# A change to a kernel

A Trainium2 kernel in raw Bass. Each change is traced through the code before it is run; then its result is given, and at the end why.

## The inputs

From the reference program:

~~~python
kernel_name = 'mk_sandwich_d1_jaxref_r8_b0f2b5'
~~~

The reference program's inputs, by name, type and shape:

~~~text
L0_attn_x: float32 [8, 256, 256]
L0_attn_Wq: float32 [256, 256]
L0_attn_Wk: float32 [256, 64]
L0_attn_Wv: float32 [256, 64]
L0_attn_Wo: float32 [256, 256]
L0_attn_b_out: float32 [256]
L0_ffn_w_router: float32 [8, 256]
L0_ffn_wg: float32 [8, 640, 256]
L0_ffn_wu: float32 [8, 640, 256]
L0_ffn_wd: float32 [8, 256, 640]
L0_ffn_sg: float32 [2, 640, 256]
L0_ffn_su: float32 [2, 640, 256]
L0_ffn_sd: float32 [2, 256, 640]
~~~

## The kernel

This version passes the check below. Parts that the changes do not touch are left out, as marked.

~~~python
from contextlib import ExitStack
import concourse.bass as bass
from concourse import mybir
F32 = mybir.dt.float32
F32R = mybir.dt.float32r
BF16 = mybir.dt.bfloat16
U32 = mybir.dt.uint32
ALU = mybir.AluOpType
ACT = mybir.ActivationFunctionType
AXX = mybir.AxisListType.X
P = 128
NB = 8
NT = 16
NG = 8
# ... lines 15 to 23 left out
DENSE = TG * IC
CHUNKS = [(0, c % IC, 1) for c in range(DENSE)]
for k in range(NK):
    CHUNKS += [(k + 1, m, 1) for m in range(IC)] if UNITS[k][1] == 2 else [(k + 1, 0, 2), (k + 1, 2, 2), (k + 1, 4, 1)]
LAST = len(CHUNKS)
CHUNKS += [(NK + 1, c % IC, 1) for c in range(DENSE)]
NC = len(CHUNKS)
AHEAD = 20000
PIECES = ((0, 2), (2, 4), (4, 5))
EPS = 1e-5
# ... lines 34 to 42 stand in the diff
JOIN = 64
# ... lines 44 to 55 stand in the diff
ORDER = "x a 2 b d l s1 s0 m0 s2 w m1 v t V m2 m3 s3 T W"
PICKS = ((0, 14), (14, 2))
TAILS = (3, 2, 1, 2, 2, 3, 1, 1, 3, 3, 1, 2, 1, 3)
RANK, TOKEN, ROWS0 = 11, 17, 19.0
PICK = {3: [(0, 0)], 4: [(0, 1)], 5: [(0, 2), (0, 3), (0, 4)], 6: [(0, 5), (0, 6)], 7: [(0, 7), (0, 8)], 8: [(0, 9), (1, 0), (1,
        1)], 9: [(1, 2), (1, 3), (1, 4), (1, 5), (1, 6), (1, 7), (1, 8), (1, 9)]}
CHOOSE = {9: [0], 10: [1, 2, 3, 4, 5, 6, 7, 8], 12: [9, 10, 11, 12], 13: [13, 14], 14: [15], 15: [16, 17, 18, 19],
          17: [20, 21], 18: [22]}
def sequence(c):
    return CHUNKS[c][0]
# ... lines 66 to 75 left out
def splits():
# ... lines 77 to 82 left out
    for q in range(1, NK + 2):
        for m in range(IC):
            use = first.get((q, m), LAST + m)
            w = max([n for n in range(min(use, LAST)) if at[n] <= at[min(use, LAST)] - AHEAD] + [DENSE - 2])
            if q == 1:
                w = DENSE - 2 if m < 2 else DENSE - 1
            elif q == 2:
                w = DENSE + m
            elif q == 3:
                w = DENSE + IC + m // 2
            elif q == NK + 1:
                w = LAST - IC + m
# ... lines 95 to 100 stand in the diff
    for n in range(64):
        ahead.setdefault(n - min(LEAD, LEAD + n // 2), []).append(n)
    halves, turns, turned, pairs, divided = [], [], [], [], []
    soon = [t for t, at in STATS]
    def sides(n):
        for t, at in STATS:
            if n == at:
                out.extend((("f_stats", t), ("f_dev", t)))
        for b in range(NB):
# ... lines 110 to 115 stand in the diff
                            out.append((what, 2 * b + T))
                            if out[-1] == ("f_dev", 1):
                                out.append(("mean", 0))
    def step(n):
        firsts = ahead.get(n, [])
        for o in ORDER.split():
            if o == "2" and 0 <= n < 64:
                out.append(("pass2", n))
            if o == "x" and 0 <= n < 64:
                out.append(("exp", n))
# ... lines 126 to 231 left out
def banks(stages):
    use, after, lates, pair, count, ring, crossed = {}, {}, {}, {}, [0] * 8, [3, 4, 5, 6], 0
    for s in stages:
        if s[0] == "ring":
            ring = list(s[1])
        elif s[0] in ("mean", "f_qkv", "early", "late", "turn", "back", "b_turn", "b_out", "b_turn2", "b_route"):
# ... lines 238 to 259 left out
        elif s[0] in ("rank", "token", "xt", "cross"):
# ... lines 261 to 271 left out
        self.eng, self.known = eng, {}
    def wait_ge(self, sem, value):
        if value > self.known.get(sem, 0):
            self.eng.wait_ge(sem, value)
            self.known[sem] = value
def build(nc, x, xt, wqkv, wo, bout, wr, wsh, wa, wb, wc, rope, cf32, cbf, crf, out):
    ctx = ExitStack()
    with ctx:
# ... lines 280 to 329 left out
        QC = ab("QC", [P, 2, 32, 64], BF16)
        KC = ab("KC", [P, 2, NG, 2, 64], BF16)
        WQ = ab("WQ", [P, 2, 384], F32)
        ROPE = ab("ROPE", [P, 2, 16], F32)
        mean = ab("mean", [P, P], F32)
        RQ = ab("RQ", [P, 2, 384], F32)
        RA = ab("RA", [P, 2, 320], F32)
        RB = ab("RB", [P, 2, 320], F32)
        RR = ab("RR", [P, 2, 320], F32)
        RT = ab("RT", [P, 2, 320], F32)
        QT = ab("QT", [P, 3, 16, 256], BF16)
        KT = ab("KT", [P, 3, NG, 256], BF16)
        VZ = ab("VZ", [P, 4, 2, 4, 96], F32)
# ... lines 343 to 406 left out
        d_x = [sem(f"d_x{b}") for b in range(NB)]
        d_q, d_k = ([sem(f"d_{n}{T}") for T in range(2)] for n in "qk")
        d_nm = [sem(f"d_nm{a}") for a in range(2)]
        d_cf, d_wq, d_rp, d_cb, d_wo, d_bo, d_wr, d_cr, d_out = (
            sem(n) for n in ("d_cf", "d_wq", "d_rp", "d_cb", "d_wo", "d_bo", "d_wr", "d_cr", "d_out"))
# ... lines 412 to 418 left out
        zero, bare = sem("zero"), sem("bare")
        wo_s, wo_c, d_b3 = sem("wo_s"), sem("wo_c"), sem("d_b3")
        f_st, f_mv, f_ve, f_rs = (sem(n) for n in ("f_st", "f_mv", "f_ve", "f_rs"))
        d_xt = [sem(f"d_xt{b}") for b in range(NB)]
# ... lines 423 to 425 left out
        c_st, c_mv, c_ve, c_rs, c_x2, c_xh, c_nb = (sem(n) for n in ("c_st", "c_mv", "c_ve", "c_rs", "c_x2", "c_xh", "c_nb"))
        o_st, o_mv, o_ve, o_rs, o_n, o_y = (sem(n) for n in ("o_st", "o_mv", "o_ve", "o_rs", "o_n", "o_y"))
        r_a, r_r = sem("r_a"), sem("r_r")
        q_1, q_2, q_3, q_4 = (sem(f"q_{k}") for k in range(1, 5))
        k_1, k_2, k_3, k_4, k_5 = (sem(f"k_{k}") for k in range(1, 6))
        v_1 = sem("v_1")
        n_0, n_1, n_2, n_3 = (sem(f"n_{k}") for k in range(4))
        right0, top0, laid, n_m, scored, expd, pv, sums, zeroed, ev = (sem(n) for n in ("right0", "top0", "laid", "n_m", "scored", "expd", "pv", "sums", "zeroed", "ev"))
        wrs, w_hi, w_lo, h_hi, h_lo, dn, rt, x_hi, ymix = (
            sem(n) for n in ("wrs", "w_hi", "w_lo", "h_hi", "h_lo", "dn", "rt", "x_hi", "ymix"))
# ... lines 436 to 449 stand in the diff
            n = wide_of(c)
            if narrow(c):
                o = src[:, 0:2 * n].rearrange("p (i m f) -> p i m f", m=2, f=128)
                return o[:, :, 0, :], o[:, :, 1, :]
            return src[:, 0:n], src[:, 512 - n:512]
        def raw_of(q):
            return (q + 1) % 2 if q else 0
        def gathered(k):
            return 16 * sum(UNITS[j][1] for j in range(k % 2, k + 1, 2))
        def mixed(e, c):
# ... lines 460 to 462 left out
        def lowered(e, c):
            if c >= 0 and narrow(c):
                read(e, ("cross", c))
            elif c >= 0:
                e.wait_ge(h_lo, sum(not narrow(k) for k in range(c + 1)))
        def turned_in(e, i):
            e.wait_ge(d_q[i % 2], 16 * (i // 2 + 1))
            e.wait_ge(d_k[i % 2], 16 * (i // 2 + 1))
        def read(e, key):
            if key in use:
                b, k = use[key]
                e.wait_ge(free[b], k)
# ... lines 475 to 480 left out
        def _(eng):
# ... lines 482 to 494 left out
            def side(n, a, lo, hi):
                return KT[64 * a:64 * a + 64, n // 8 % 3, n % 8, lo:hi]
            def heads(n, a, lo, hi):
                g = n % 8
                return QT[64 * a:64 * a + 64, n // 8 % 3, 2 * g:2 * g + 2, lo:hi]
# ... lines 500 to 504 left out
            def corners(o, a, m):
                own = slice(64 * a, 64 * a + 64)
                lo = 64 * (a ^ m)
                mm(o[:, :, lo:lo + 64], (ident, other)[m][own, :], upper[own, :].unsqueeze(1).broadcast_to([64, 2, 64]), m == 0, False)
# ... lines 509 to 554 left out
            def weigh(n):
# ... lines 556 to 558 left out
                e.wait_ge(v_1, 2 * b + 2)
# ... lines 560 to 562 left out
                for kb in range(2):
                    for r in range(4):
# ... lines 565 to 568 left out
                        t = mm(o, VZ[:, b % 4, kb, g // 2, 32 * m:32 * m + 32], PF[:, n % 3, at:at + n_q],
                               m + kb == 0, m == 1 and kb == 1)
                t.then_inc(pv, 1)
            def up(c):
# ... lines 573 to 577 left out
                if dense(c):
                    tg = (c if c < DENSE else c - LAST) // IC
                    for t in range(4):
                        read(e, ("b_turn2", 4 * tg + t))
# ... lines 582 to 593 left out
                read(e, ("xt", q - 1))
# ... lines 595 to 624 left out
            def down(c, tiles=None):
# ... lines 626 to 630 left out
                for k in range(parts) if tiles is None else tiles:
# ... lines 632 to 639 left out
                    for m, (l, r) in enumerate(((HH, hi), (HH, lo), (HL, hi))):
# ... lines 641 to 645 left out
            def ranks():
# ... lines 647 to 651 left out
                for t in range(NT - 1):
                    mm(bank(c, 8 * t + 8, 128).rearrange("p (t e) -> p t e", e=8), CR[:, 128:256],
                       SELB[:, t, :].unsqueeze(1).broadcast_to([P, NT - 1 - t, NE]), False)
# ... lines 655 to 676 left out
            for s in stages:
                what, i = s[0], s[1]
                if what == "mean":
                    e.wait_ge(zero, 1)
# ... lines 681 to 686 left out
                elif what == "f_qkv":
                    e.wait_ge(centred, 1)
                    read(e, ("mean", 0))
# ... lines 690 to 694 left out
                    else:
                        e.wait_ge(wq_l, 2)
                        e.wait_ge(xt_l, i - SPLIT + 1)
                        for k in range(2):
                            for m, (a, w) in enumerate(((0, 0), (0, 1), (1, 0))):
# ... lines 700 to 723 left out
                elif what == "b_turn":
                    for k in range(4):
                        read(e, ("back", 4 * (i // 2) + k))
                    half_turn(s, CTX[:, i // 2 % 2, i % 2, :], identf)
                elif what == "b_out":
                    read(e, ("b_turn", i))
# ... lines 730 to 740 left out
                elif what == "b_route":
                    read(e, ("b_turn2", i))
# ... lines 743 to 770 left out
        def _(eng):
            e = Waits(eng)
            eng.dma_start(WQ[:, :, :], wqkv.rearrange("(k p) n -> p k n", p=P)).then_inc(d_wq, 16)
            def copy(o, i):
                return eng.activation(o, i, ACT.Copy)
            e.wait_ge(zero, 1)
            copy(YC[:, 0, 0:1], mean[:, 0:1])
            for s in stages:
                what, i = s[0], s[1]
                made_by = {"f_taken": "f_qkv", "turned": "turn",
                           "b_turned": "b_turn", "b_taken": "b_out", "b_high": "b_turn2", "b_kept": "b_route", "xt": "xt"}.get(what)
                if made_by:
                    c, k = use[made_by, i]
                if what == "f_taken":
                    made(e, ("f_qkv", i))
                    e.wait_ge(f_rs, i + 1)
                    e.wait_ge(r_a, i - 1)
                    e.wait_ge(v_1, i - 1)
                    eng.activation(RQ[:, i % 2, :], bank(c, 0, 384), ACT.Copy, scale=RS[:, i:i + 1]).then_inc(free[c], 1)
                elif what == "cut":
                    e.wait_ge(centred, 1)
                    read(e, ("mean", 0))
                    copy(WQX[:, 0, i, :], WQ[:, i, :]).then_inc(wq_h, 1)
                elif what == "f_split" and i >= SPLIT:
# ... lines 795 to 820 stand in the diff
                        e.wait_ge(d_nm[a], 16 * (i - 1))
                    copy(NMT[:, i % 2, :], bank(c, 0, 128).bitcast(BF16)[0:48, :]).then_inc(free[c], 1)
                elif what == "exp":
                    e.wait_ge(scored, 2 * i + 2)
                    e.wait_ge(pv, i - 2)
                    eng.activation(PF[:, i % 3, :], PS[:, 0:1536], ACT.Exp, scale=SCALE).then_inc(expd, 1)
                elif what == "weighed":
                    h = i
                    e.wait_ge(pv, 2 * h + 2)
                    made(e, ("back", h - 2))
                    copy(YC[:, h % 2, :], bank(7, 0, 256)).then_inc(ev, 1)
                elif what == "b_turned":
                    made(e, ("b_turn", i))
                    made(e, ("b_out", i - 2))
                    copy(CTT[:, i % 2, :], bank(c, 0, 256)).then_inc(free[c], 1)
                elif what == "b_taken":
# ... lines 837 to 839 left out
                    copy(YY[:, i % 2, :], bank(c, 0, 256)).then_inc(b_y, 1)
# ... lines 841 to 844 left out
                elif what == "b_high":
                    made(e, ("b_turn2", i))
                    copy(XH[:, :, 128 * i:128 * i + 128],
                         bank(c, 0, 256).rearrange("p (k t) -> p k t", k=2)).then_inc(c_xh, 1)
                elif what == "b_kept":
                    made(e, ("b_route", i))
                    copy(EW[:, i, :], bank(c, 0, 16)).then_inc(free[c], 1)
                elif what == "split":
# ... lines 853 to 857 left out
                    if q == 0:
                        turned_in(e, 15)
                        e.wait_ge(v_1, 16)
# ... lines 861 to 864 left out
                    copy(WH[q % 2][:, 768 * m:768 * m + 768], RAW[raw_of(q)][:, 768 * m:768 * m + 768]).then_inc(w_hi, 1)
# ... lines 866 to 872 left out
                elif what == "hh":
                    n = wide_of(i)
                    e.wait_ge(dn, i - 3)
                    if narrow(i):
                        made(e, ("cross", i))
                        copy(HH[:, i % 4, 0:n], bank(use["cross", i][0], 0, n)).then_inc(h_hi, 1)
                    else:
                        mixed(e, i)
                        copy(HH[:, i % 4, 0:n], HF[:, i % 2, 0:n]).then_inc(h_hi, 1)
                elif what == "xt":
# ... lines 883 to 886 left out
                    copy(XGH[:, i % 2, 0:n], bank(c, 0, n)).then_inc(x_hi, 1)
                elif what == "down" and not dense(i) and ends(i):
# ... lines 889 to 894 left out
                    copy(YO[:, q % 2, 0:n, :].rearrange("p q d -> p (q d)"), bank(b, 0, 256 * n)).then_inc(free[b], 1)
# ... lines 896 to 906 left out
        @block.vector
        def _(eng):
            e = Waits(eng)
            eng.memset(VZ[:, :, :, :, :], 0.0).then_inc(bare, 1)
            eng.memset(ones3[:, :], 0.0).then_inc(bare, 1)
            eng.memset(B3[:, :], 0.0).then_inc(bare, 1)
            e.wait_ge(bare, 1)
            eng.memset(VZ[:, :, :, :, :].rearrange("p b k a (m x) -> p (b k a m) x", x=48)[:, :, 8:9], 1.0).then_inc(bare, 1)
            e.wait_ge(bare, 2)
            eng.memset(ones3[0:3, :], 1.0).then_inc(bare, 1)
# ... lines 917 to 958 stand in the diff
                e.wait_ge(n_1, k // 4 - 1)
                if part == 0:
                    c = use["early", k][0]
                    made(e, ("early", k))
                    eng.tensor_reduce(o, bank(c).rearrange("p (h t) -> p h t", t=128), AXX, ALU.max, negate=True).then_inc(free[c], 1)
                else:
                    c = lates[k][0]
                    e.wait_ge(laid, 2 * k + 2)
                    eng.tensor_reduce(o.rearrange("p (j a) -> p a j", a=2), bank(c, 0, 1024).rearrange("p (a j t) -> p a j t", a=2, j=2),
                                      AXX, ALU.max, negate=True).then_inc(n_m, 1)
            def divide(k):
# ... lines 970 to 973 left out
                read(e, ("back", k - 1))
# ... lines 975 to 977 left out
                eng.tensor_tensor(CTX[:, b % 2, :, 64 * a:64 * a + 64].rearrange("p t (h d) -> p t h d", d=8), src[:, :, :, 0:8],
                                  RC[:, :, :].unsqueeze(3).broadcast_to([P, 2, 8, 8]), ALU.mult).then_inc(free[c], 1)
            def prepare(k):
                if k < 3:
# ... lines 982 to 987 left out
                    eng.tensor_scalar(src[:, :], src[:, :], MV[:, 48 + k, 0:1], None, ALU.subtract, ALU.bypass).then_inc(wo_c, 1)
                elif k == 3:
# ... lines 990 to 992 left out
                    eng.tensor_tensor(BR[:, 0, :], BO[0:1, :], BB[:, 0, :], ALU.subtract).then_inc(wo_c, 1)
                elif k == 4:
# ... lines 995 to 997 left out
                    eng.tensor_tensor(BB[:, 2, :], BR[:, 0, :], BB[:, 1, :], ALU.subtract).then_inc(wo_c, 1)
                elif k == 5:
# ... lines 1000 to 1003 left out
                    eng.tensor_tensor(WRX[:, :, 1, :], w, WRX[:, :, 0, :].bitcast(F32), ALU.subtract).then_inc(wrs, 1)
            def pick(part, k):
                t0, n = PICKS[part]
                sel = picked[part]
                w = slice(8 * t0, 8 * t0 + 8 * n)
                sg, s1, s2 = SG[:, 0, w], SG[:, 1, w], SG[:, 2, w]
                f = sg.rearrange("p (t e) -> p t e", e=8).unsqueeze(2).broadcast_to([P, n, 8, 8])
                m = sg.unsqueeze(2).broadcast_to([P, 8 * n, 8]).rearrange("p (t e) f -> p t e f", e=8)
                r = slice(64 * t0, 64 * t0 + 64 * n)
# ... lines 1013 to 1015 left out
                if k == 0:
                    for t in range(t0, t0 + n):
                        read(e, ("b_route", t))
                    t = eng.tensor_tensor(ES[:, t0:t0 + n, :], EW[:, t0:t0 + n, 0:8], EW[:, t0:t0 + n, 8:16], ALU.add)
                elif k == 2:
                    t = eng.tensor_scalar(s1, ES[:, t0:t0 + n, :].rearrange("p t e -> p (t e)"), 1.0, None, ALU.add, ALU.bypass)
# ... lines 1022 to 1027 left out
                elif k == 6:
                    t = eng.tensor_tensor(l.rearrange("p (t k) -> p t k", t=n), q.rearrange("p (t k) -> p t k", t=n),
                                          LT.unsqueeze(1).broadcast_to([P, n, 64]), ALU.mult)
                elif k == 7:
                    t = eng.tensor_tensor(q, g, l, ALU.add)
                elif k == 8:
                    t = eng.tensor_reduce(s1, q.rearrange("p (n f) -> p n f", f=8), AXX, ALU.add)
# ... lines 1035 to 1038 left out
            def places():
# ... lines 1040 to 1042 left out
                eng.scalar_tensor_tensor(out=CUM[:, :, :], in0=BASE[:, :, :], scalar=1.0 / 256, in1=NBK[:, :, :], op0=ALU.mult, op1=ALU.add).then_inc(lay, 1)
                eng.tensor_scalar(BACK1[:, 0, :], NBK[:, 0, :], 256.0, None, ALU.mult, ALU.bypass)
                eng.tensor_scalar(BACK1[:, 1, :], BASE[:, 1, :], 0.5, None, ALU.mult, ALU.bypass).then_inc(lay, 1)
                eng.tensor_tensor(SL[:, :, :], rank, BASE[:, 0, :].unsqueeze(1).broadcast_to([P, NT, NE]), ALU.add)
                e.wait_ge(lay, 3)
                eng.tensor_scalar(FST[:, 0:1], CUM[:, 0, 7:8], 2.0, float(SUB - NE), ALU.mult, ALU.max).then_inc(lay, 1)
                eng.tensor_tensor(EQ[:, :, :], rank, BACK1[:, 0, :].unsqueeze(1).broadcast_to([P, NT, NE]), ALU.is_ge).then_inc(free[c], 1)
                eng.scalar_tensor_tensor(out=BACK1[:, 2, :], in0=CUM[:, 0, :], scalar=-256.0, in1=BACK1[:, 1, :], op0=ALU.mult, op1=ALU.add).then_inc(lay, 1)
                e.wait_ge(lay, 4)
                eng.tensor_scalar(FST[:, 1:2], FST[:, 0:1], 128.0, None, ALU.mult, ALU.bypass).then_inc(lay, 1)
                e.wait_ge(lay, 6)
                eng.tensor_scalar(CUM[:, 1, :], CUM[:, 1, :], FST[:, 0:1], None, ALU.add, ALU.bypass)
                eng.tensor_scalar(BACK1[:, 1, :], BACK1[:, 2, :], FST[:, 1:2], None, ALU.add, ALU.bypass).then_inc(lay, 1)
                e.wait_ge(lay, 7)
                e.wait_ge(free[c], n)
                eng.tensor_tensor(EQ[:, :, :], EQ[:, :, :], BACK1[:, 1, :].unsqueeze(1).broadcast_to([P, NT, NE]), ALU.mult).then_inc(lay, 1)
                e.wait_ge(lay, 8)
                eng.tensor_tensor(SL[:, :, :], SL[:, :, :], EQ[:, :, :], ALU.add).then_inc(lay, 1)
                e.wait_ge(lay, 9)
                eng.tensor_tensor(SL[:, :, :], SL[:, :, :], SG[:, 2, :].rearrange(te, e=8), ALU.mult).then_inc(rt, 1)
            def choose(k):
# ... lines 1064 to 1070 left out
                if k == 0:
                    t = eng.tensor_tensor(SG[:, 1, :], sg, SG[:, 2, :], ALU.mult)
                elif k == 1:
                    t = eng.tensor_reduce(SM[:, 0, :], SG[:, 1, :].rearrange(te, e=8), AXX, ALU.add)
                elif k == 2:
                    t = eng.reciprocal(SM[:, 1, :], SM[:, 0, :])
                elif k == 3:
                    made(e, ("rank", 0))
                    b = use["rank", 0][0]
                    eng.tensor_tensor(CMB[:, :, :], SG[:, 1, :].rearrange(te, e=8),
                                      SM[:, 1, :].unsqueeze(2).broadcast_to([P, NT, 8]), ALU.mult)
                    t = eng.tensor_copy(CNT[:, :], bank(b, 128, 136))
                elif k == 4:
                    t = eng.tensor_tensor(C64[:, :, :, :], CNT[:, :].unsqueeze(1).unsqueeze(3).broadcast_to([P, 2, 8, 8]),
                                          k256.rearrange("p (w k) -> p w k", k=8).unsqueeze(2).broadcast_to([P, 2, 8, 8]), ALU.is_gt)
                elif k == 5:
                    eng.tensor_reduce(NBK[:, :, :], C64[:, :, :, :], AXX, ALU.add).then_inc(lay, 1)
                    e.wait_ge(lay, 1)
                    t = eng.tensor_tensor(NBK[:, 1, :], NBK[:, 1, :], NBK[:, 0, :], ALU.subtract)
                elif k == 6:
                    t = eng.tensor_tensor(C64[:, :, :, :], NBK[:, :, :].unsqueeze(2).broadcast_to([P, 2, 8, 8]),
                                          LT256.rearrange("p (e k) -> p e k", k=8).unsqueeze(1).broadcast_to([P, 2, 8, 8]), ALU.mult)
                elif k == 7:
                    t = eng.tensor_reduce(BASE[:, :, :], C64[:, :, :, :], AXX, ALU.add)
# ... lines 1095 to 1097 left out
                elif k == 9:
                    eng.tensor_reduce(SAB[:, 1, :], SL[:, :, :], AXX, ALU.max)
                    t = eng.tensor_reduce(SUMS[:, :], SL[:, :, :], AXX, ALU.add)
                elif k == 10:
                    eng.tensor_tensor(EQ[:, :, :], SL[:, :, :], SAB[:, 1, :].unsqueeze(2).broadcast_to([P, NT, NE]), ALU.is_equal)
                    t = eng.tensor_tensor(SAB[:, 0, :], SUMS[:, :], SAB[:, 1, :], ALU.subtract)
                elif k == 11:
                    t = eng.tensor_copy(SIDX[:, :], SAB[:, :, :].rearrange("p c t -> p (c t)"))
                elif k == 12:
# ... lines 1107 to 1111 left out
                    t = eng.tensor_tensor(E46[:, :, :], LOF[:, 1, :].unsqueeze(2).broadcast_to([P, 2 * NT, SUB]),
                                          iota[:, 0:SUB].unsqueeze(1).broadcast_to([P, 2 * NT, SUB]), ALU.is_equal)
                elif k in (14, 15, 16, 17):
                    w = slice(8 * (k - 14), 8 * (k - 14) + 8)
                    t = eng.tensor_tensor(ALO[:, w, :], LOF[:, 0, w].unsqueeze(2).broadcast_to([P, 8, P]),
                                          iota.unsqueeze(1).broadcast_to([P, 8, P]), ALU.is_equal)
                elif k == 18:
                    t = eng.tensor_tensor(OHV[:, :, 0, :], E46[:, :, :], tvec.unsqueeze(2).broadcast_to([P, 2 * NT, SUB]), ALU.mult)
                elif k == 19:
                    t = eng.tensor_scalar(OHV[:, :, 1, :], E46[:, :, :], pcol, None, ALU.mult, ALU.bypass)
                elif k == 13:
                    eng.tensor_tensor(GE[:, :, :, :], units.rearrange("p (w k) -> p w k", w=2).unsqueeze(3).broadcast_to([P, 2, NK, NE]),
                                      CUM[:, :, :].unsqueeze(2).broadcast_to([P, 2, NK, NE]), ALU.is_ge)
                    eng.tensor_tensor(EQ[:, :, :], EQ[:, :, :], CMB[:, :, :], ALU.mult).then_inc(rt, 1)
                    e.wait_ge(rt, 14)
                    eng.tensor_reduce(EB[:, :, :], GE[:, :, :, :], AXX, ALU.add).then_inc(rs_, 1)
                    e.wait_ge(rs_, 3)
                    eng.scalar_tensor_tensor(out=EB[:, 0, :], in0=EB[:, 0, :], scalar=NE - 0.5, in1=EB[:, 0, :], op0=ALU.is_lt, op1=ALU.mult).then_inc(rs_, 1)
                    e.wait_ge(rs_, 4)
                    eng.tensor_tensor(EB[:, 0, :], EB[:, 0, :], EB[:, 1, :], ALU.add).then_inc(rs_, 1)
                    e.wait_ge(rs_, 5)
                    eng.tensor_scalar(EB[:, 0, :], EB[:, 0, :], float(NE - 1), float(P), ALU.min, ALU.mult).then_inc(rs_, 1)
                    e.wait_ge(rs_, 6)
                    t = eng.tensor_scalar(WIDX[:, :], EB[:, 0, :], pcol, None, ALU.add, ALU.bypass)
                    t.then_inc(w_idx, 1)
                    return
                elif k == 20:
# ... lines 1139 to 1142 left out
                    t = eng.scalar_tensor_tensor(out=XIDX[:, :], in0=IDS[:, 0:SUB], scalar=float(P), in1=IDS[:, SUB:2 * SUB],
                                                 op0=ALU.mult, op1=ALU.add)
                elif k == 21:
                    eng.tensor_reduce(WAB[:, 1, :], EQ[:, :, :], AXX, ALU.add)
                    t = eng.tensor_tensor(CMB[:, :, :], CMB[:, :, :], EQ[:, :, :], ALU.subtract)
                elif k == 22:
                    t = eng.tensor_reduce(WAB[:, 0, :], CMB[:, :, :], AXX, ALU.add)
                t.then_inc(rt, 1)
            def up(c):
                n = wide_of(c)
                b, k = use["up", c, 1] if dense(c) else use["up", c]
                if dense(c):
                    read(e, ("up", c, 0))
# ... lines 1156 to 1163 left out
                eng.tensor_tensor(hf, ss, both(c, bank(b))[1], ALU.mult).then_inc(free[b], 1)
            def combine(c):
                tg = (c if c < DENSE else c - LAST) // IC
                e.wait_ge(dn, c + 1)
                for q in (2, 3, 0, 1) if c == DENSE - 1 else range(4):
# ... lines 1169 to 1173 left out
                    else:
                        e.wait_ge(ymix, 2 * i + 2)
                        t = eng.tensor_tensor(ACC[:, i, :], o, ACC[:, i, :], ALU.add)
                    if q % 2:
                        t.then_inc(free[b], 1)
            def mix(i):
# ... lines 1180 to 1184 left out
                for k in range(2):
                    e.wait_ge(ymix, 2 * i + k)
                    eng.scalar_tensor_tensor(out=ACC[:, i, :], in0=YG[:, i % (NT - 1), k, :], scalar=WAB[:, k, i:i + 1], in1=ACC[:, i, :],
                                             op0=ALU.mult, op1=ALU.add).then_inc(ymix, 1)
            for s in stages:
                what, i = s[0], s[1]
                if what == "mean":
                    c = use[s][0]
                    made(e, s)
                    for k in range(2):
                        eng.tensor_tensor(WQ[:, k, :], WQ[:, k, :], bank(c, 0, 384), ALU.subtract).then_inc((centred, free[c])[k], 1)
                elif what == "f_stats":
                    e.wait_ge(d_x[i // 2], 16)
                    eng.bn_stats(BN[:, i, :], X1[:, i, :]).then_inc(f_st, 1)
                elif what == "f_dev":
                    e.wait_ge(f_st, i + 1)
# ... lines 1201 to 1210 stand in the diff
                    fourth(i)
                elif what == "tops":
                    maxima(i, 0)
                elif what == "lates":
                    maxima(i, 1)
                elif what == "divide":
                    divide(i)
                elif what == "b_add":
                    e.wait_ge(b_rs, i + 1)
                    e.wait_ge(b_y, i + 1)
                    eng.scalar_tensor_tensor(out=X1[:, i, :], in0=YY[:, i % 2, :], scalar=RS[:, 16 + i:17 + i], in1=X1[:, i, :],
                                             op0=ALU.mult, op1=ALU.add).then_inc(b_x1, 1)
# ... lines 1223 to 1228 left out
                elif what == "b_low":
                    c, k = use["b_turn2", i]
                    e.wait_ge(c_xh, i + 1)
                    eng.tensor_tensor(XL[:, :, 128 * i:128 * i + 128], bank(c, 0, 256).rearrange("p (k t) -> p k t", k=2),
                                      XH[:, :, 128 * i:128 * i + 128].bitcast(F32), ALU.subtract).then_inc(free[c], 1)
                elif what == "prepare":
                    prepare(i)
                elif what == "split":
                    q, m = s[1], s[2]
                    c = slice(768 * m, 768 * m + 768)
                    e.wait_ge(w_hi, IC * q + m + 1)
                    eng.tensor_tensor(WL[q % 2][:, c], RAW[raw_of(q)][:, c], WH[q % 2][:, c].bitcast(F32), ALU.subtract).then_inc(w_lo, 1)
# ... lines 1241 to 1246 left out
                elif what == "hl":
                    n = wide_of(i)
                    e.wait_ge(h_hi, i + 1)
                    if narrow(i):
                        c = use["cross", i][0]
                        eng.tensor_tensor(HL[:, i % 4, 0:n], bank(c, 0, n), HH[:, i % 4, 0:n].bitcast(F32), ALU.subtract).then_inc(free[c], 1)
                    else:
                        eng.tensor_tensor(HL[:, i % 4, 0:n], HF[:, i % 2, 0:n], HH[:, i % 4, 0:n].bitcast(F32), ALU.subtract).then_inc(h_lo, 1)
                elif what == "xt":
# ... lines 1256 to 1258 left out
                    eng.tensor_tensor(XGL[:, i % 2, 0:n], bank(c, 0, n), XGH[:, i % 2, 0:n].bitcast(F32), ALU.subtract).then_inc(free[c], 1)
# ... lines 1260 to 1273 left out
                elif what == "last":
# ... lines 1275 to 1278 left out
                    eng.tensor_tensor(ACC[:, i, :], bank(b, 0, 256), ACC[:, i, :], ALU.add).then_inc(l_acc, 1)
# ... lines 1280 to 1283 left out
                    if i == NT - 1:
                        e.wait_ge(o_mv, i + 1)
                        eng.tensor_scalar(VE[:, i:i + 1], MV[:, i, 1:2], EPS, None, ALU.add, ALU.bypass).then_inc(l_ve, 1)
                elif what == "scale":
                    e.wait_ge(o_rs, i + 1)
                    eng.tensor_scalar(VE[:, i:i + 1], MV[:, i, 0:1], RS[:, i:i + 1], -1.0, ALU.mult, ALU.mult).then_inc(l_nb, 1)
                elif what == "finish":
# ... lines 1291 to 1293 left out
                    else:
                        e.wait_ge(l_n, i - LAST4 + 1)
                        eng.tensor_tensor(X1[:, i, :], X1[:, i, :], ACC[:, i, :], ALU.add).then_inc(o_z, 1)
        @block.gpsimd
        def _(eng):
            e = Waits(eng)
            eng.memset(mean[:, :], 1.0 / 256).then_inc(zero, 1)
            eng.memset(mhalf[:, :], -0.5)
            eng.memset(QC[:, :, :, 48:64], 0.0).then_inc(zero, 1)
            eng.memset(KC[:, :, :, :, 48:64], 0.0).then_inc(zero, 1)
            e.wait_ge(zero, 3)
            eng.memset(KC[:, :, :, :, 48:51], 1.0)
            e.wait_ge(d_cb, 16)
            for T in range(2):
                own = slice(51 + 3 * T, 54 + 3 * T)
                eng.tensor_copy(QC[:, T, :, own], CB[:, 320:323].unsqueeze(1).broadcast_to([P, 32, 3]))
                t = eng.tensor_copy(KC[:, T, :, :, own], CB[:, 323:326].unsqueeze(1).unsqueeze(2).broadcast_to([P, NG, 2, 3]))
            t.then_inc(zero, 1)
            def deviation(i, ve, rs, k):
                eng.tensor_scalar(VE[:, i:i + 1], MV[:, i, 1:2], EPS, None, ALU.add, ALU.bypass).then_inc(ve, 1)
                e.wait_ge(ve, k + 1)
                eng.tensor_tensor(RS[:, i:i + 1], VE[:, i:i + 1], mhalf[:, :], ALU.pow).then_inc(rs, 1)
            def neg(m, part):
# ... lines 1317 to 1319 left out
                if part == 0:
                    for k in range(4):
                        read(e, ("early", 4 * m + k))
# ... lines 1323 to 1325 left out
                elif part == 1:
                    e.wait_ge(n_0, m + 1)
                    eng.tensor_tensor(nr, src, nb[:, :, :, 0, :], ALU.subtract).then_inc(n_1, 1)
# ... lines 1329 to 1331 left out
                else:
                    e.wait_ge(n_2, m + 1)
                    eng.tensor_tensor(nb[:, :, :, 2, :], nr, nb[:, :, :, 1, :], ALU.subtract).then_inc(n_3, 1)
# ... lines 1335 to 1368 left out
            for s in stages:
# ... lines 1370 to 1373 left out
                    neg(i, s[2])
                elif what == "cut":
                    e.wait_ge(wq_h, i + 1)
                    eng.tensor_tensor(WQX[:, 1, i, :], WQ[:, i, :], WQX[:, 0, i, :].bitcast(F32), ALU.subtract).then_inc(wq_l, 1)
                elif what == "f_split" and i >= SPLIT:
                    part = slice(128 * i, 128 * i + 128)
                    made(e, ("f_qkv", i - 2))
                    e.wait_ge(xt_h, i - SPLIT + 1)
                    eng.tensor_tensor(XTX[:, i % 2, 1, :, :], XT[:, :, part], XTX[:, i % 2, 0, :, :].bitcast(F32), ALU.subtract).then_inc(xt_l, 1)
                elif what == "f_dev":
# ... lines 1384 to 1394 stand in the diff
                    e.wait_ge(b_ve, i + 1)
                    eng.tensor_tensor(RS[:, 16 + i:17 + i], VE[:, 16 + i:17 + i], mhalf[:, :], ALU.pow).then_inc(b_rs, 1)
                elif what == "b_dev2":
                    e.wait_ge(c_mv, i + 1)
                    deviation(32 + i, c_ve, c_rs, i)
                    e.wait_ge(c_rs, i + 1)
                    eng.tensor_scalar(BN[:, 16 + i, 1:2], MV[:, 32 + i, 0:1], RS[:, 32 + i:33 + i], -1.0, ALU.mult, ALU.mult).then_inc(c_nb, 1)
                elif s == ("choose", 13):
                    for k in range(3):
                        weights(1, k)
# ... lines 1405 to 1424 left out
                elif what == "finish" and i < LAST4:
                    e.wait_ge(o_n, i + 1)
                    eng.tensor_tensor(X1[:, i, :], X1[:, i, :], ACC[:, i, :], ALU.add).then_inc(o_y, 1)
        @block.sync
        def _(eng):
# ... lines 1430 to 1438 left out
            eng.dma_start(ROPE[:, :, :], rope).then_inc(d_rp, 16)
# ... lines 1440 to 1447 left out
                eng.dma_start(CF[:, :], cf32).then_inc(d_cf, 16)
                eng.dma_start(WO[:, :, :], wo.rearrange("(k p) n -> p k n", p=P)).then_inc(d_wo, 16)
                eng.dma_start(BO[:, :], bout).then_inc(d_bo, 16)
                eng.dma_start(WRF[:, :], wr).then_inc(d_wr, 16)
                eng.dma_start(CR[:, :].bitcast(mybir.dt.uint16), crf).then_inc(d_cr, 16)
            def shared(j, q, k):
                lo, hi = PIECES[k]
                if q:
                    e.wait_ge(w_lo, IC * (NK - 1) + hi)
                eng.dma_start(RAW[raw_of(q)][:, 768 * lo:768 * hi], wsh[j, :, 768 * lo:768 * hi]).then_inc(d_sh[k], 16)
# ... lines 1458 to 1475 stand in the diff
                elif what == "turned":
                    b, h = i // 2, i % 2
                    read(e, ("turn", i))
                    for a in range(2):
                        eng.dma_start(QT[64 * a + 48:64 * a + 51, b % 3, 8 * h:8 * h + 8, :],
                                      NMT[24 * a:24 * a + 24, i % 2, :]).then_inc(d_nm[a], 16)
                    if i == 0:
                        load_xt(3)
                        if 3 not in early:
# ... lines 1485 to 1538 left out
def kernel(L0_attn_x, L0_attn_Wq, L0_attn_Wk, L0_attn_Wv, L0_attn_Wo, L0_attn_b_out, L0_ffn_w_router,
# ... lines 1540 to 1551 left out
    data = {
# ... lines 1553 to 1556 left out
        "bout": np.broadcast_to(np.asarray(L0_attn_b_out)[None, :], (128, 256)),
# ... lines 1558 to 1577 left out
~~~

## The check

Each version is built for the chip and then run in the instruction-level simulator with its race detector on. The run must end, and the outputs must be finite and agree with the reference within bounds. A version can fail by a data race, a semaphore race, a deadlock, NaN or inf, wrong values, a read of memory that it has not written, or a refusal by the build. The simulator fills memory that was never written with NaN and refuses most reads of bytes that still belong to an earlier tile. The race detector takes semaphore waits and drains, with what follows from them, as order. Queue order serves between TensorE's matmuls and transposes, except in the row-tile case below; on another engine it does not order a compute instruction's write after an earlier compute instruction's read, whatever the distance. It also counts as data races, when nothing orders them, two engines on one PSUM bank and 32-partition quadrant, reads included; two matmuls from different row tiles of one tiling mode into one bank and quadrant; and two Pool instructions in which different Q7 cores both read or both write the same 16 partitions, the cores being counted from each operand's start partition. A wait on an engine's compute instruction covers its earlier compute instructions. Most reads of SBUF or PSUM bytes last written under another tensor's name are refused, padding included.

## Change 1, to the kernel above

~~~diff
--- before.py
+++ after.py
@@ -34,9 +34,8 @@
 LEAD = 7
 START = -24
 LAGS = (8, 12)
-LAG = 16
+LAG = 8
 EARLY = 55
-SOON = 16
 SHARED = 8
 SPLIT = 6
 WARM = {"mean": (12,), "f_qkv": (0, 0, 0, 34), "early": (14, 5, 4, 3, 3, 3, 3), "late": (6,)}
@@ -44,12 +43,9 @@
 LAST4 = NT - 4
 SCALE = 8 ** -0.5
 NEVER = -1e30
-FRONT = {"f_split": -88, "f_stats": -96, "f_dev": -93, "f_qkv": -78, "f_taken": -78, "f_rope": -74, "f_first": -69, "f_second": -67, "f_third":
-         -63, "q": -59, "k": -57, "k_first": -68, "k_third": -64, "f_fourth": -62, "k_twice": -61}
-FRONT0 = {"f_stats": -108, "f_dev": -111, "f_qkv": -87, "f_taken": -87, "f_rope": -83, "f_first": -81, "f_second": -80,
-          "f_third": -77, "q": -77, "k": -74, "k_first": -81, "k_third": -80, "f_fourth": -77, "k_twice": -73}
-FRONT1 = {"f_stats": -98, "f_dev": -95, "f_qkv": -77, "f_taken": -78, "f_rope": -78, "f_first": -78, "f_second": -71, "f_third":
-          -68, "q": -60, "k": -59, "k_first": -77, "k_third": -71, "f_fourth": -67, "k_twice": -66}
+FRONT = {'f_split': -88, 'f_stats': -96, 'f_dev': -93, 'f_qkv': -78, 'f_taken': -78, 'f_rope': -74, 'f_cross': -74, 'f_first': -69, 'f_second': -67, 'f_also': -67, 'f_third': -63, 'q': -59, 'k': -57, 'f_fourth': -62, 'k_twice': -61, 'q_first': -68, 'q_next': -68, 'k_first': -68, 'q_third': -64, 'q_last': -64, 'k_third': -64}
+FRONT0 = {'f_stats': -108, 'f_dev': -111, 'f_qkv': -87, 'f_taken': -87, 'f_rope': -83, 'f_cross': -83, 'f_first': -81, 'f_second': -80, 'f_also': -80, 'f_third': -77, 'q': -77, 'k': -74, 'f_fourth': -77, 'k_twice': -73, 'q_first': -81, 'q_next': -81, 'k_first': -81, 'q_third': -80, 'q_last': -80, 'k_third': -80}
+FRONT1 = {'f_stats': -98, 'f_dev': -95, 'f_qkv': -77, 'f_taken': -78, 'f_rope': -78, 'f_cross': -78, 'f_first': -78, 'f_second': -71, 'f_also': -71, 'f_third': -68, 'q': -60, 'k': -59, 'f_fourth': -67, 'k_twice': -66, 'q_first': -77, 'q_next': -77, 'k_first': -77, 'q_third': -71, 'q_last': -71, 'k_third': -71}
 BACK = {"b_turn": 46, "b_turned": 45, "b_out": 53, "b_taken": 54, "b_dev": 55, "b_add": 57, "b_stats2": 61, "b_dev2": 63,
         "b_norm2": 66, "b_turn2": 70, "b_high": 69, "b_low": 68, "b_route": 75, "b_kept": 73}
 STATS = ((4, -50), (5, -48), (6, -46), (7, -44), (8, -42), (9, -40))
@@ -95,6 +91,9 @@
             c = max(c, w, user(q - 2, m) + 1 if q > 1 else 0)
             out.setdefault(c, []).append((q, m))
     return out
+SINGLE = 1
+JOINED = ("f_rope", "f_cross", "f_first", "f_second", "f_also", "f_third", "f_fourth", "q_first", "q_next", "k_first", "q_third", "q_last",
+          "k_third", "k_twice", "q", "k")
 def plan():
     out = []
     ahead = {}
@@ -110,6 +109,8 @@
             for stages, lag in (((FRONT0, FRONT1)[b] if b < 2 else FRONT, LAGS[b] if b < 2 else LAG), (BACK, 16)):
                 for what, at in stages.items():
                     for T in range(2):
+                        if T == 0 and b >= SINGLE and what in JOINED:
+                            continue
                         if what in ("f_stats", "f_dev") and 2 * b + T in soon:
                             continue
                         if n == max(32 * b + at + lag * T, 4 * START):
@@ -436,14 +437,17 @@
         silu, rs_, w_idx, lay = sem("silu"), sem("slots"), sem("w_idx"), sem("lay")
         stages = plan()
         use, after, lates = banks(stages)
+        def tiles_of(i):
+            return range(0 if i >= 2 * SINGLE else i % 2, i % 2 + 1)
         def parts_of(i):
-            T = i % 2
-            r = RQ[:, T, :]
-            return (T, r, VZ[:, (i // 2) % 4, T, :, :].rearrange("p a (m x) -> p a m x", x=48), r[:, 320:384].rearrange("p (a m d) -> p a m d", m=2, d=8),
-                    RR[:, i % 2, :].rearrange("p (h d) -> p h d", d=8),
-                    RT[:, i % 2, :].rearrange("p (h d) -> p h d", d=8),
-                    QC[:, T, :, :].rearrange("p h (s d) -> p h s d", d=8),
-                    KC[:, T, :, :, :].rearrange("p h u (s d) -> p h u s d", d=8))
+            n = len(tiles_of(i))
+            t = slice(i % 2 + 1 - n, i % 2 + 1)
+            r = RQ[:, t, :]
+            return (n, t, r, VZ[:, (i // 2) % 4, t, :, :].rearrange("p t a (m x) -> p t (a m) x", x=48), r[:, :, 320:384].rearrange("p t (a d) -> p t a d", d=8),
+                    RR[:, t, :].rearrange("p t (h d) -> p t h d", d=8),
+                    RT[:, t, :].rearrange("p t (h d) -> p t h d", d=8),
+                    QC[:, t, :, :].rearrange("p t h (s d) -> p t h s d", d=8),
+                    KC[:, t, :, :, :].rearrange("p t h u (s d) -> p t h u s d", d=8))
         def dense(c):
             return not DENSE <= c < LAST
         def both(c, src):
@@ -795,26 +799,34 @@
                     e.wait_ge(d_xt[i // 2], 16)
                     made(e, ("f_qkv", i - 2))
                     copy(XTX[:, i % 2, 0, :, :], XT[:, :, 128 * i:128 * i + 128]).then_inc(xt_h, 1)
+                elif what in ("q_first", "q_next") and tiles_of(i)[0] <= i % 2 - (what == "q_next"):
+                    n, t, r, vb, v, R, Rt, Q, K = parts_of(i)
+                    m = n - 1 - (what == "q_next")
+                    e.wait_ge(r_r, i + 1)
+                    e.wait_ge(zero, 5)
+                    e.wait_ge(d_q[tiles_of(i)[m]], 16 * (i // 2))
+                    copy(Q[:, m, :, 0:3, :], R[:, m, 0:32, :].unsqueeze(2).broadcast_to([P, 32, 3, 8])).then_inc(q_1, 1)
                 elif what == "k_first":
-                    T, r, vb, v, R, Rt, Q, K = parts_of(i)
+                    n, t, r, vb, v, R, Rt, Q, K = parts_of(i)
                     e.wait_ge(r_r, i + 1)
-                    e.wait_ge(zero, 4)
-                    if i < SOON:
-                        e.wait_ge(d_q[T], 16 * (i // 2))
-                        copy(Q[:, :, 0:3, :], R[:, 0:32, :].unsqueeze(2).broadcast_to([P, 32, 3, 8])).then_inc(q_1, 1)
-                    e.wait_ge(d_k[T], 16 * (i // 2))
-                    copy(K[:, :, 0, 1:6:2, :], R[:, 32:40, :].unsqueeze(2).broadcast_to([P, 8, 3, 8])).then_inc(k_1, 1)
+                    e.wait_ge(zero, 5)
+                    for m, T in enumerate(tiles_of(i)):
+                        e.wait_ge(d_k[T], 16 * (i // 2))
+                        copy(K[:, m, :, 0, 1:6:2, :], R[:, m, 32:40, :].unsqueeze(2).broadcast_to([P, 8, 3, 8])).then_inc(k_1, 1)
+                elif what in ("q_third", "q_last") and tiles_of(i)[0] <= i % 2 - (what == "q_last"):
+                    n, t, r, vb, v, R, Rt, Q, K = parts_of(i)
+                    m = n - 1 - (what == "q_last")
+                    e.wait_ge(q_2, i + 1)
+                    copy(Q[:, m, :, 3:5, :], Rt[:, m, 0:32, :].unsqueeze(2).broadcast_to([P, 32, 2, 8])).then_inc(q_3, 1)
                 elif what == "k_third":
-                    T, r, vb, v, R, Rt, Q, K = parts_of(i)
-                    if i < SOON:
-                        e.wait_ge(q_2, i + 1)
-                        copy(Q[:, :, 3:5, :], Rt[:, 0:32, :].unsqueeze(2).broadcast_to([P, 32, 2, 8])).then_inc(q_3, 1)
+                    n, t, r, vb, v, R, Rt, Q, K = parts_of(i)
                     e.wait_ge(k_2, i + 1)
-                    copy(K[:, :, 0, 2:5:2, :], Rt[:, 32:40, :].unsqueeze(2).broadcast_to([P, 8, 2, 8])).then_inc(k_3, 1)
+                    for m in range(n):
+                        copy(K[:, m, :, 0, 2:5:2, :], Rt[:, m, 32:40, :].unsqueeze(2).broadcast_to([P, 8, 2, 8])).then_inc(k_3, 1)
                 elif what == "k_twice":
-                    T = i % 2
+                    n, t = parts_of(i)[0:2]
                     e.wait_ge(k_5, i + 1)
-                    copy(KC[:, T, :, 1, 0:48], KC[:, T, :, 0, 0:48]).then_inc(k_4, 1)
+                    copy(KC[:, t, :, 1, 0:48], KC[:, t, :, 0, 0:48]).then_inc(k_4, n)
                 elif what == "turned":
                     made(e, ("turn", i))
                     for a in range(2):
@@ -917,42 +929,44 @@
             def normed(o, src, i):
                 return eng.tensor_scalar(o, src, MV[:, i, 0:1], RS[:, i:i + 1], ALU.subtract, ALU.mult)
             def rope_part(i):
-                T, r, vb, v, R, Rt, Q, K = parts_of(i)
-                qk = r[:, 0:320].rearrange("p (h x d) -> p h x d", x=2, d=4)
-                C = ROPE[:, T, 0:8].unsqueeze(1).broadcast_to([P, 40, 8])
-                S = ROPE[:, T, 8:16].unsqueeze(1).broadcast_to([P, 40, 8]).rearrange("p h (x d) -> p h x d", d=4)
-                rb = RB[:, T, :].rearrange("p (h x d) -> p h x d", x=2, d=4)
-                read(e, ("f_qkv", i))
+                n, t, r, vb, v, R, Rt, Q, K = parts_of(i)
+                C = ROPE[:, t, 0:8].unsqueeze(2).broadcast_to([P, n, 40, 8])
+                for m in range(n):
+                    read(e, ("f_qkv", i - m))
                 e.wait_ge(d_rp, 16)
-                eng.tensor_tensor(RA[:, T, :].rearrange("p (h d) -> p h d", d=8), r[:, 0:320].rearrange("p (h d) -> p h d", d=8), C, ALU.mult)
-                eng.tensor_tensor(rb[:, :, 0, :], qk[:, :, 1, :], S[:, :, 0, :], ALU.mult)
-                eng.tensor_tensor(rb[:, :, 1, :], qk[:, :, 0, :], S[:, :, 1, :], ALU.mult).then_inc(r_a, 1)
+                eng.tensor_tensor(RA[:, t, :].rearrange("p t (h d) -> p t h d", d=8), r[:, :, 0:320].rearrange("p t (h d) -> p t h d", d=8), C, ALU.mult)
+            def cross_part(i):
+                n, t, r, vb, v, R, Rt, Q, K = parts_of(i)
+                qk = r[:, :, 0:320].rearrange("p t (h x d) -> p t h x d", x=2, d=4)
+                S = ROPE[:, t, 8:16].rearrange("p t (x d) -> p t x d", d=4)
+                rb = RB[:, t, :].rearrange("p t (h x d) -> p t h x d", x=2, d=4)
+                for m in range(n):
+                    read(e, ("f_qkv", i - m))
+                e.wait_ge(d_rp, 16)
+                for x in range(2):
+                    f = eng.tensor_tensor(rb[:, :, :, x, :], qk[:, :, :, 1 - x, :], S[:, :, x, :].unsqueeze(2).broadcast_to([P, n, 40, 4]), ALU.mult)
+                f.then_inc(r_a, n)
             def first(i):
-                T, r, vb, v, R, Rt, Q, K = parts_of(i)
+                n, t, r, vb, v, R, Rt, Q, K = parts_of(i)
                 e.wait_ge(r_a, i + 1)
-                eng.tensor_tensor(RR[:, T, :], RA[:, T, :], RB[:, T, :], ALU.add).then_inc(r_r, 1)
-                e.wait_ge(r_r, i + 1)
-                e.wait_ge(zero, 4)
-                if i >= SOON:
-                    e.wait_ge(d_q[T], 16 * (i // 2))
-                    eng.tensor_copy(Q[:, :, 0:3, :], R[:, 0:32, :].unsqueeze(2).broadcast_to([P, 32, 3, 8])).then_inc(q_1, 1)
+                eng.tensor_tensor(RR[:, t, :], RA[:, t, :], RB[:, t, :], ALU.add).then_inc(r_r, n)
             def second(i):
-                T, r, vb, v, R, Rt, Q, K = parts_of(i)
+                n, t, r, vb, v, R, Rt, Q, K = parts_of(i)
                 e.wait_ge(q_1, i + 1)
-                eng.tensor_tensor(Rt[:, 0:32, :], R[:, 0:32, :], Q[:, :, 0, :], ALU.subtract).then_inc(q_2, 1)
+                eng.tensor_tensor(Rt[:, :, 0:32, :], R[:, :, 0:32, :], Q[:, :, :, 0, :], ALU.subtract).then_inc(q_2, n)
+            def also(i):
+                n, t, r, vb, v, R, Rt, Q, K = parts_of(i)
                 e.wait_ge(k_1, i + 1)
-                eng.tensor_tensor(Rt[:, 32:40, :], R[:, 32:40, :], K[:, :, 0, 1, :], ALU.subtract).then_inc(k_2, 1)
+                eng.tensor_tensor(Rt[:, :, 32:40, :], R[:, :, 32:40, :], K[:, :, :, 0, 1, :], ALU.subtract).then_inc(k_2, n)
             def third(i):
-                T, r, vb, v, R, Rt, Q, K = parts_of(i)
+                n, t, r, vb, v, R, Rt, Q, K = parts_of(i)
                 e.wait_ge(q_2, i + 1)
-                if i >= SOON:
-                    eng.tensor_copy(Q[:, :, 3:5, :], Rt[:, 0:32, :].unsqueeze(2).broadcast_to([P, 32, 2, 8])).then_inc(q_3, 1)
                 e.wait_ge(q_3, i + 1)
-                eng.tensor_tensor(Q[:, :, 5, :], Rt[:, 0:32, :], Q[:, :, 3, :], ALU.subtract).then_inc(q_4, 1)
+                eng.tensor_tensor(Q[:, :, :, 5, :], Rt[:, :, 0:32, :], Q[:, :, :, 3, :], ALU.subtract).then_inc(q_4, n)
             def fourth(i):
-                T, r, vb, v, R, Rt, Q, K = parts_of(i)
+                n, t, r, vb, v, R, Rt, Q, K = parts_of(i)
                 e.wait_ge(k_3, i + 1)
-                eng.tensor_tensor(K[:, :, 0, 0, :], Rt[:, 32:40, :], K[:, :, 0, 2, :], ALU.subtract).then_inc(k_5, 1)
+                eng.tensor_tensor(K[:, :, :, 0, 0, :], Rt[:, :, 32:40, :], K[:, :, :, 0, 2, :], ALU.subtract).then_inc(k_5, n)
             def maxima(k, part):
                 h, q = k // 4 % 2, k % 4
                 o = NM[:, h, part, 4 * q:4 * q + 4]
@@ -1201,10 +1215,14 @@
                     eng.bn_aggr(MV[:, i, :], BN[:, i, :]).then_inc(f_mv, 1)
                 elif what == "f_rope":
                     rope_part(i)
+                elif what == "f_cross":
+                    cross_part(i)
                 elif what == "f_first":
                     first(i)
                 elif what == "f_second":
                     second(i)
+                elif what == "f_also":
+                    also(i)
                 elif what == "f_third":
                     third(i)
                 elif what == "f_fourth":
@@ -1384,11 +1402,12 @@
                     e.wait_ge(f_mv, i + 1)
                     deviation(i, f_ve, f_rs, i)
                 elif what == "f_rope":
-                    T, r, vb, v, R, Rt, Q, K = parts_of(i)
-                    read(e, ("f_qkv", i))
+                    n, t, r, vb, v, R, Rt, Q, K = parts_of(i)
+                    for m in range(n):
+                        read(e, ("f_qkv", i - m))
                     e.wait_ge(pv, 8 * (i // 2 - 3))
                     e.wait_ge(bare, 1)
-                    eng.tensor_copy(vb[:, :, :, 0:8], v).then_inc(v_1, 1)
+                    eng.tensor_copy(vb[:, :, :, 0:8], v).then_inc(v_1, n)
                 elif what == "b_dev":
                     read(e, ("b_out", i))
                     eng.tensor_scalar(VE[:, 16 + i:17 + i], BN[:, 16 + i, 0:1], 1.0 / 256, EPS, ALU.mult, ALU.add).then_inc(b_ve, 1)
@@ -1458,18 +1477,20 @@
             for s in stages:
                 what, i = s[0], s[1]
                 if what == "q":
-                    b, T = i // 2, i % 2
+                    b = i // 2
                     e.wait_ge(q_4, i + 1)
                     e.wait_ge(scored, 16 * (b - 2))
-                    eng.dma_start_transpose(QT[:, b % 3, :, 128 * T:128 * T + 128],
-                                            QC[:, T, :, :].rearrange("p h d -> p (h d)")).then_inc(d_q[T], 16)
+                    for T in tiles_of(i):
+                        eng.dma_start_transpose(QT[:, b % 3, :, 128 * T:128 * T + 128],
+                                                QC[:, T, :, :].rearrange("p h d -> p (h d)")).then_inc(d_q[T], 16)
                 elif what == "k":
-                    b, T = i // 2, i % 2
+                    b = i // 2
                     e.wait_ge(k_4, i + 1)
                     e.wait_ge(scored, 16 * (b - 2))
-                    eng.dma_start_transpose(KT[:, b % 3, :, 128 * T:128 * T + 128],
-                                            KC[:, T, :, :, :].rearrange("p n u d -> p (n u d)")).then_inc(d_k[T], 16)
-                    if T and b < NB - 2 and b != 1:
+                    for T in tiles_of(i):
+                        eng.dma_start_transpose(KT[:, b % 3, :, 128 * T:128 * T + 128],
+                                                KC[:, T, :, :, :].rearrange("p n u d -> p (n u d)")).then_inc(d_k[T], 16)
+                    if i % 2 and b < NB - 2 and b != 1:
                         load_xt(b + 2)
                         if b + 2 not in early:
                             load_x(b + 2)
~~~

### Trace

1. Hunks in order.
 - Constants: `LAG` 16 to 8, `SOON` removed. The FRONT tables gain `f_cross`, `f_also`, `q_first`, `q_next`, `q_third`, `q_last`.
 - `SINGLE = 1` and `JOINED` are added. `plan()` drops the T = 0 stage of joined names for b >= 1.
 - `tiles_of` and `parts_of`: views of RQ, VZ, RR, RT, QC and KC gain a tile dimension.
 - ScalarE: q copies become own stages (q_1, q_3); the `zero` wait goes from 4 to 5; `k_twice` increments k_4 by n.
 - VectorE: rope is split in two, `also` is separated, increments become n on r_a, r_r, q_2, k_2, q_4, k_5. Its own `zero`, `d_q` and `r_r` waits go.
 - VectorE dispatch of `f_cross` and `f_also`. GpSimd: v_1 by n.
 - Sync: transposes loop over `tiles_of(i)`.

2. Tiles by hand. `range(0 if i >= 2 * SINGLE else i % 2, i % 2 + 1)` gives i=0: [0]; i=1: [1]; i=3, 5, ..., 15: [0, 1]. Even i >= 2 is skipped for joined names. In `parts_of`, `slice(i % 2 + 1 - n, i % 2 + 1)` is 0:1, 1:2, and 0:2. Tiles and slices agree.

3. Do the shapes hold for n=2?
 - R is [P,2,40,8]. C is [P,2,8] unsqueezed at 2 and broadcast to [P,2,40,8].
 - `rb[:, :, :, x, :]` is [P,2,40,4], and so are `qk[:, :, :, 1 - x, :]` and S after its broadcast.
 - `K[:, :, :, 0, 0, :]` is [P,2,8,8], against `Rt[:, :, 32:40, :]` [P,2,8,8].
 - VZ's `(a m)` merges strides 96 and 48 into a single stride of 48 over 8, giving [P,2,8,8] after 0:8, as v has.
 - The per-tile ScalarE copies are [P,32,3,8], [P,8,3,8], [P,32,2,8] and [P,8,2,8]. Every pattern has at most three free dimensions.

4. Counts of the joined semaphores. i=0 and i=1 each add 1; i=3 adds 2, total 4 = i+1; i=15 ends at 16. For q_1, `q_first` uses m = 1 (T=1) and `q_next` m = 0 (T=0), one increment each, so `e.wait_ge(q_1, i + 1)` needs both. For i=0 the `q_next` guard is 0 <= -1 and for i=1 it is 1 <= 0, both false. k_1 and k_3 rise by one per loop trip and k_4 by n. All balance.

5. RQ reuse. `f_taken` for i=4 writes RQ tile 0 after `r_a >= 3` and `v_1 >= 3`. Both jump from 2 to 4 when the joint i=3 work finishes, so the reads of tile 0 are done. The r_a increment sits on the last cross multiply, which also covers the earlier RA multiply on that engine. For i=3 the bounds are 2, reached by i=1, the last user of tile 1. Closed.

6. Does removing `e.wait_ge(r_r, i + 1)` from `first` leave RA or RR unordered? VectorE's `second` waits on q_1, and ScalarE raises q_1 only after `e.wait_ge(r_r, i + 1)`, so the chain carries it. RR's readers `second` and `also` raise q_2 and k_2. `third` waits for q_2, and `fourth` waits for k_3, which ScalarE raises only after k_2. RR is therefore ordered before the next `first`.

7. Rt and QC reuse. `third` reads Rt and raises q_4; sync waits on it before the transpose; ScalarE's next q copy waits `d_q[tiles_of(i)[m]] >= 16 * (i // 2)`, and the next `second` waits on that copy. For i=3 this is 16 on each tile, supplied by i=0 for T=0 and i=1 for T=1. The K side runs through k_5, k_4, d_k and k_1 likewise. Each in-flight slot keeps its own semaphore, and the next 16 is added only after the previous one was awaited. The Trainium skill's DMA page says only the full count shows that all data landed, which these waits ask for.

8. The transposes are still all issued from sync, a single HWDGE stream, so the skill's warning on two transposing streams is not met by the added loop.

9. The changed `e.wait_ge(zero, 5)` in `q_first` and `k_first`. Which instructions raise `zero`? GpSimd's prologue is printed in full, from the engine's start through `def deviation`:
 - `eng.memset(mean[:, :], 1.0 / 256).then_inc(zero, 1)` gives 1.
 - `eng.memset(mhalf[:, :], -0.5)` gives none.
 - `eng.memset(QC[:, :, :, 48:64], 0.0).then_inc(zero, 1)` gives 2.
 - `eng.memset(KC[:, :, :, :, 48:64], 0.0).then_inc(zero, 1)` gives 3, then `e.wait_ge(zero, 3)`.
 - `eng.memset(KC[:, :, :, :, 48:51], 1.0)` gives none.
 - `t.then_inc(zero, 1)` stands outside the T loop and runs once, giving 4.

10. Is there a fifth increment elsewhere? The VectorE prologue raises only `bare`. The ScalarE prologue raises only `d_wq`. The diff adds no `then_inc(zero, ...)`, and the old waits in ScalarE and VectorE asked for 4, exactly the prologue's total. Some sync, TensorE and later GpSimd lines are left out; none of the printed lines raises `zero`, and printed loads carry their own d_ semaphores.

11. What follows if 4 is the final value? The first arrival is `q_first` for i=0 or `k_first` for i=0 on ScalarE, both at -81 in FRONT0. ScalarE stops there, as `Waits.wait_ge` emits a wait for 5. No q_1 or k_1 is raised, so VectorE stops in `second(0)` at `e.wait_ge(q_1, 1)`, sync stops at `e.wait_ge(q_4, 1)`, and TensorE stops for lack of transposed tiles. Nothing downstream of that point raises `zero`, so the stall is permanent.

12. Could something else surface before it? The work ahead of that point is statistics, the mean, q/k/v projection, rope and the add for i=0, whose operands check out in steps 3 to 5. The new n=2 accesses all lie after the stall.

13. Weighing: the shapes, tile counts and reuse chains close. The one fault found is the wait for 5 on a semaphore whose printed increments sum to 4; it holds on every schedule and is met in the first tile. The only escape is an increment in unseen lines. The forecast is a deadlock.

Verdict before the run: it deadlocks (chance of passing: 12 in 100).

### Result

The version deadlocked.

~~~text
DeadlockException: Deadlock detected!
simulate(): machine quiescent with 21 timeline(s) still parked — deadlock:
  core 0 I-10486: parked on SemWait { wait: SyncWait { sync_type: semaphore, id: 113, ant_name: Some("free5"), wait_mode: sem_ge_imm, wait_value: Some(1), wait_reg: None }, receive_overhead_ns: 35 }
  core 0 I-116: parked on SemWait { wait: SyncWait { sync_type: semaphore, id: 124, ant_name: Some("d_q0"), wait_mode: sem_ge_imm, wait_value: Some(16), wait_reg: None }, receive_overhead_ns: 12 }
  core 0 I-11771: parked on SemWait { wait: SyncWait { sync_type: semaphore, id: 222, ant_name: Some("q_4"), wait_mode: sem_ge_imm, wait_value: Some(1), wait_reg: None }, receive_overhead_ns: 0 }
[cut]
~~~

## Trying a fix

Steps 9 to 11 found it: `zero` ends at 4, but `q_first` and `k_first` wait for 5. The cut message fits: sync is parked on `q_4` at 1, and `d_q0` never reaches 16. Both waits must ask for 4, which already covers the whole prologue.

~~~diff
--- before.py
+++ after.py
@@ -804,5 +804,5 @@
                     m = n - 1 - (what == "q_next")
                     e.wait_ge(r_r, i + 1)
-                    e.wait_ge(zero, 5)
+                    e.wait_ge(zero, 4)
                     e.wait_ge(d_q[tiles_of(i)[m]], 16 * (i // 2))
                     copy(Q[:, m, :, 0:3, :], R[:, m, 0:32, :].unsqueeze(2).broadcast_to([P, 32, 3, 8])).then_inc(q_1, 1)
@@ -810,5 +810,5 @@
                     n, t, r, vb, v, R, Rt, Q, K = parts_of(i)
                     e.wait_ge(r_r, i + 1)
-                    e.wait_ge(zero, 5)
+                    e.wait_ge(zero, 4)
                     for m, T in enumerate(tiles_of(i)):
                         e.wait_ge(d_k[T], 16 * (i // 2))
~~~

The fourth increment sits on the last prologue copy, so a wait for 4 still orders all constant writes to QC and KC before the first copies and transposes. No count is added. The remaining risk is what the stall hid: joint two-tile accesses, the shorter `LAG` and its bank order. The joined counts and the order of rope, cross, first, second and also hold on paper, so a pass is likely. Chance of passing: 88 in 100.

The patched version passed the check.

The pass confirms that four increments of `zero` are enough, and that the joint two-tile work, the shorter `LAG` and the bank order, all hidden by the stall, hold in the simulator; the patched version was not run on a chip. The patch cures the fault at both waits and gives up no part of the change. The two hunks were run together, so neither is proven alone.

## Why change 1 failed

The deciding rule comes from the code: a wait above the total of a semaphore's increments cannot be met, on any schedule. Before the change both ScalarE and VectorE asked for 4, exactly the total that GpSimd's prologue supplies, and the increment after its T loop also covers the memsets before it.

A chip would likely hang too: the engines synchronize only through semaphores, and the Trainium skill's page on debugging hangs names an unsatisfiable semaphore wait as a usual cause. That was not run.

The trace in hindsight. Steps 9 to 11 decided it, and they hold. Step 10 rested in part on left-out sync, TensorE and GpSimd lines for the absence of a fifth increment; the deadlock, and the pass of the patched version with both waits at 4, settle that doubt. The joined n=2 accesses checked in steps 3 to 7 were not reached in the failing run; the patched version ran them and passed.

To carry over. When a change alters the value in a semaphore wait, or an increment of that semaphore, add up every increment of it, counting one inside a loop once per trip and one placed after a loop once, and compare the sum with the value that the wait asks for.
